# A change to a kernel

A Trainium2 kernel in Tile for eight cores. Each change is traced through the code before it is run; then its result is given, and at the end why.

## The reference

~~~python
import numpy as np
import jax
import jax.numpy as jnp
def _softmax(x, axis=-1):
    return jax.nn.softmax(x, axis=axis)
def _gelu(x):
    return jax.nn.gelu(x, approximate=True)
def _silu(x):
    return jax.nn.silu(x)
def _sigmoid(x):
    return jax.nn.sigmoid(x)
def _layernorm(x, axis=-1, eps=1e-05):
    m = jnp.mean(x, axis=axis, keepdims=True)
    v = jnp.var(x, axis=axis, keepdims=True)
    return (x - m) / jnp.sqrt(v + eps)
def _scatter_add(tgt, idx, src, axis=0):
    return tgt.at[idx].add(src)
def _segment_sum(src, seg, n):
    return jax.ops.segment_sum(src, seg, n)
kernel_name = 'mk_adaln_d1_jaxref_r8_7e6d00'
def setup_float32(seed: int=0):
    np.random.seed(seed)
    _w = jnp.asarray
    def _L0_attn_setup():
        import jax, jax.numpy as jnp
        import numpy as np
        B, S, D = (8, 256, 128)
        EPS = 1e-07
        def _loc_weights(steps):
            idx = jnp.arange(steps)
            location = jnp.abs(idx[None, :] - idx[:, None]).astype(jnp.float32)
            lw = 1.0 / (location + EPS) * (location != 0).astype(jnp.float32)
            return lw
        key = jax.random.key(0)
        kx, kw = jax.random.split(key)
        x = jax.random.normal(kx, (B, S, D), dtype=jnp.float32)
        limit = float(np.sqrt(6.0 / (D + D)))
        W = jax.random.uniform(kw, (D, D), dtype=jnp.float32, minval=-limit, maxval=limit)
        b = jnp.zeros((D,), dtype=jnp.float32)
        return {'x': x, 'W': W, 'b': b}
    _L0_attn_in = _L0_attn_setup()
    def _L0_ffn_setup():
        import jax, jax.numpy as jnp
        import numpy as np
        D_MODEL, D_FF, N_EXPERTS, TOP_K = (128, 512, 8, 2)
        BATCH, SEQ = (2, 256)
        key = jax.random.key(0)
        ks = jax.random.split(key, 10)
        s = 0.02
        return {'x': jax.random.normal(ks[0], (BATCH, SEQ, D_MODEL), jnp.float32), 'Wg': jax.random.normal(ks[1], (D_MODEL, N_EXPERTS), jnp.float32) * s, 'W1': jax.random.normal(ks[2], (N_EXPERTS, D_MODEL, D_FF), jnp.float32) * s, 'b1': jnp.zeros((N_EXPERTS, D_FF), jnp.float32), 'W2': jax.random.normal(ks[3], (N_EXPERTS, D_FF, D_MODEL), jnp.float32) * s, 'b2': jnp.zeros((N_EXPERTS, D_MODEL), jnp.float32), 'Ws1': jax.random.normal(ks[4], (D_MODEL, D_FF), jnp.float32) * s, 'bs1': jnp.zeros((D_FF,), jnp.float32), 'Ws2': jax.random.normal(ks[5], (D_FF, D_MODEL), jnp.float32) * s, 'bs2': jnp.zeros((D_MODEL,), jnp.float32)}
    _L0_ffn_in = _L0_ffn_setup()
    _L0_c = _w((lambda *s: np.random.randn(*s).astype(np.float32) * 0.05)(8, 128))
    _L0_wmod = _w((lambda *s: np.random.randn(*s).astype(np.float32) * 0.05)(128, 6 * 128) * 128 ** (-0.5))
    _d = {'L0_attn_x': _L0_attn_in['x'], 'L0_attn_W': _L0_attn_in['W'], 'L0_attn_b': _L0_attn_in['b'], 'L0_ffn_Wg': _L0_ffn_in['Wg'], 'L0_ffn_W1': _L0_ffn_in['W1'], 'L0_ffn_b1': _L0_ffn_in['b1'], 'L0_ffn_W2': _L0_ffn_in['W2'], 'L0_ffn_b2': _L0_ffn_in['b2'], 'L0_ffn_Ws1': _L0_ffn_in['Ws1'], 'L0_ffn_bs1': _L0_ffn_in['bs1'], 'L0_ffn_Ws2': _L0_ffn_in['Ws2'], 'L0_ffn_bs2': _L0_ffn_in['bs2'], 'L0_c': _L0_c, 'L0_wmod': _L0_wmod}
    _x0 = _d['L0_attn_x']
    _d['L0_attn_x'] = jax.random.normal(jax.random.fold_in(jax.random.key(0), 1), (8, 1024, 128), dtype=_x0.dtype)
    del _x0
    return _d
def reference_float32(L0_attn_x, L0_attn_W, L0_attn_b, L0_ffn_Wg, L0_ffn_W1, L0_ffn_b1, L0_ffn_W2, L0_ffn_b2, L0_ffn_Ws1, L0_ffn_bs1, L0_ffn_Ws2, L0_ffn_bs2, L0_c, L0_wmod):
    def _L0_attn_ref(x, W, b):
        import jax, jax.numpy as jnp
        import numpy as np
        B, S, D = (8, 256, 128)
        EPS = 1e-07
        def _loc_weights(steps):
            idx = jnp.arange(steps)
            location = jnp.abs(idx[None, :] - idx[:, None]).astype(jnp.float32)
            lw = 1.0 / (location + EPS) * (location != 0).astype(jnp.float32)
            return lw
        steps = x.shape[1]
        x_tran = jnp.matmul(x, W) + b
        weights = jnp.einsum('bsd,btd->bst', x_tran, x)
        lw = _loc_weights(steps)
        weights = jnp.exp(jnp.tanh(weights * lw))
        off_diag = 1.0 - jnp.eye(steps, dtype=weights.dtype)
        weights = weights * off_diag
        weights = weights / (jnp.sum(weights, axis=-1, keepdims=True) + EPS)
        return jnp.matmul(weights, x)
    def _L0_ffn_ref(x, Wg, W1, b1, W2, b2, Ws1, bs1, Ws2, bs2):
        import jax, jax.numpy as jnp
        import numpy as np
        D_MODEL, D_FF, N_EXPERTS, TOP_K = (128, 512, 8, 2)
        BATCH, SEQ = (2, 256)
        B, S, D = x.shape
        xf = x.reshape(B * S, D)
        T = B * S
        logits = xf @ Wg
        top_vals, top_idx = jax.lax.top_k(logits, TOP_K)
        top_w = jax.nn.softmax(top_vals, axis=-1)
        combine = jnp.zeros((T, N_EXPERTS), x.dtype).at[jnp.arange(T)[:, None], top_idx].add(top_w)
        h = jax.nn.relu(jnp.einsum('td,edf->tef', xf, W1) + b1)
        sparse = jnp.einsum('te,tef,efd->td', combine, h, W2)
        sparse = sparse + combine @ b2
        shared = jax.nn.relu(xf @ Ws1 + bs1) @ Ws2 + bs2
        out = sparse + shared
        return out.reshape(B, S, D)
    x = L0_attn_x
    mod = (_silu(L0_c) @ L0_wmod).reshape(L0_c.shape[0], 6, 1, -1)
    sa, ca, ga, sb, cb, gb = (mod[:, 0], mod[:, 1], mod[:, 2], mod[:, 3], mod[:, 4], mod[:, 5])
    ga = (2 * (ga >= 0) - 1) * jnp.maximum(jnp.abs(ga), 0.25)
    gb = (2 * (gb >= 0) - 1) * jnp.maximum(jnp.abs(gb), 0.25)
    h = _layernorm(x, axis=-1) * (1 + ca) + sa
    x = x + ga * _L0_attn_ref(h, L0_attn_W, L0_attn_b)
    h = _layernorm(x, axis=-1) * (1 + cb) + sb
    x = x + gb * _L0_ffn_ref(h, L0_ffn_Wg, L0_ffn_W1, L0_ffn_b1, L0_ffn_W2, L0_ffn_b2, L0_ffn_Ws1, L0_ffn_bs1, L0_ffn_Ws2, L0_ffn_bs2)
    return x
_drawn_inputs = setup_float32
def setup_float32(seed=0):
    import zlib
    import numpy as np
    out = dict(_drawn_inputs(seed))
    spreads = {'L0_attn_b': (0.0, 0.8),
     'L0_ffn_b1': (0.0, 0.8),
     'L0_ffn_b2': (0.0, 0.462),
     'L0_ffn_bs1': (0.0, 0.8),
     'L0_ffn_bs2': (0.0, 0.336)}
    factors = {'L0_attn_W': 8.0,
     'L0_ffn_Wg': 2.872,
     'L0_ffn_W1': 5.207,
     'L0_ffn_W2': 4.073,
     'L0_ffn_Ws1': 3.706,
     'L0_ffn_Ws2': 2.849}
    for name, (base, spread) in spreads.items():
        noise = np.random.default_rng([zlib.crc32(name.encode()), seed]).standard_normal(out[name].shape)
        drawn = base * np.exp(spread * noise) if base else spread * noise
        out[name] = jnp.asarray(drawn.astype(out[name].dtype))
    for name, factor in factors.items():
        out[name] = (out[name] * factor).astype(out[name].dtype)
    return out
def setup_inputs():
    return {k: jnp.asarray(v).astype(jnp.bfloat16) for k, v in setup_float32(0).items()}
def reference(**inputs):
    out = reference_float32(**{k: v.astype(jnp.float32) for k, v in inputs.items()})
    return jax.tree.map(lambda v: v.astype(jnp.bfloat16), out)
~~~

## The kernel

This version passes the check below.

~~~python
from contextlib import ExitStack
import ml_dtypes
import numpy as np
import concourse.bass as bass
from concourse import mybir
from concourse.libnrt import (
    PhysicalAddress,
    get_dma_mask_from_physical,
    logical_to_physical_core_id,
)
F32 = mybir.dt.float32
BF = mybir.dt.bfloat16
I32 = mybir.dt.int32
ALU = mybir.AluOpType
AF = mybir.ActivationFunctionType
ET = mybir.EngineType
EIGHT = ("core_a", "core_b", "hbm")
def input_shard_spec():
    return {"L0_attn_x": (EIGHT, None, None), "L0_c": (EIGHT, None)}
def kernel(tc, ins, outs):
    nc = tc.nc
    out = outs[0]
    x, W, b = ins["L0_attn_x"], ins["L0_attn_W"], ins["L0_attn_b"]
    Wg, W1, b1 = ins["L0_ffn_Wg"], ins["L0_ffn_W1"], ins["L0_ffn_b1"]
    W2, b2 = ins["L0_ffn_W2"], ins["L0_ffn_b2"]
    Ws1, bs1 = ins["L0_ffn_Ws1"], ins["L0_ffn_bs1"]
    Ws2, bs2 = ins["L0_ffn_Ws2"], ins["L0_ffn_bs2"]
    c, wmod = ins["L0_c"], ins["L0_wmod"]
    P = 128
    J = 8
    E = 8
    GROUPS = ((0, 2), (2, 2), (4, 2), (6, 2))
    SENDS = ((0, 2), (2, 2), (4, 2), (6, 2))
    NG = len(GROUPS)
    AB = (14.0, 4.0, 2.0, 2.0)
    V, G, A, T = nc.vector, nc.gpsimd, nc.scalar, nc.tensor
    with ExitStack() as st:
        cp = st.enter_context(tc.tile_pool(name="const", bufs=1))
        wk = st.enter_context(tc.tile_pool(name="work", bufs=2))
        dp = st.enter_context(tc.tile_pool(name="dram", bufs=2, space=bass.MemoryType.DRAM))
        ps = st.enter_context(tc.tile_pool(name="psum", bufs=2, space=bass.MemoryType.PSUM))
        A.preload_act_table(AF.Tanh)
        K = 2 * J - 1
        dist = np.abs(8 * (np.arange(P)[:, None, None] - np.arange(P)[None, None, :])
                      - (np.arange(K)[None, :, None] - 7)).astype(np.float32)
        table = np.zeros((P, K + 2, P), np.float32)
        table[:, 2:] = (np.float32(1) / (dist + np.float32(1e-7))) * (dist != 0)
        table[:, 0] = np.eye(P)
        table[:, 1] = -np.eye(P)
        cdram = nc.inline_tensor(table.astype(ml_dtypes.bfloat16), name="loc_table")
        cst = cp.tile([P, K + 2, P], BF, name="cst")
        ident, negI = cst[:, 0, :], cst[:, 1, :]
        xt = cp.tile([P, J, P], BF, name="xt")
        xv = x[0].rearrange("(p j) d -> p j d", j=J)
        ccol = cp.tile([P, 1], BF, name="ccol")
        wm = cp.tile([P, 768], BF, name="wm")
        Wsb = cp.tile([P, P], BF, name="Wsb")
        bcol = cp.tile([P, 1], BF, name="bcol")
        W1r = cp.tile([P, E + 1, 512], BF, name="W1r")
        W2r = cp.tile([P, E + 1, 4, P], BF, name="W2r")
        Wgr = cp.tile([P, E], BF, name="Wgr")
        b1r = cp.tile([P, E + 1, 512], BF, name="b1r")
        b2r = cp.tile([E + 1, P], BF, name="b2r")
        V.memset(b1r[:].rearrange("p e f -> p (e f)").bitcast(I32), 0)
        nc.sync.dma_start(out=xt[:, 0:4, :], in_=xv[:, 0:4, :])
        nc.scalar.dma_start(out=ccol[:], in_=c.rearrange("o d -> d o"), allow_slow_non_contiguous=True)
        nc.sync.dma_start(out=xt[:, 4:8, :], in_=xv[:, 4:8, :])
        nc.scalar.dma_start(out=wm[:], in_=wmod[:, :])
        nc.sync.dma_start(out=cst[:, 0:2, :], in_=cdram[:, 0:2, :])
        nc.scalar.dma_start(out=Wsb[:], in_=W[:, :])
        nc.sync.dma_start(out=cst[:, 2:11, :], in_=cdram[:, 2:11, :])
        nc.scalar.dma_start(out=bcol[:], in_=b.rearrange("(d o) -> d o", o=1), allow_slow_non_contiguous=True)
        nc.sync.dma_start(out=W1r[:, 0, :], in_=Ws1[:, :])
        nc.sync.dma_start(out=W1r[:, 1:5, :], in_=W1[0:4].rearrange("e d f -> d e f"))
        nc.sync.dma_start(out=b1r[P - 1:P, 1:, :], in_=b1.rearrange("(a e) f -> a e f", a=1))
        nc.sync.dma_start(out=b1r[P - 1:P, 0:1, :], in_=bs1.rearrange("(a b f) -> a b f", a=1, b=1))
        nc.sync.dma_start(out=W1r[:, 5:9, :], in_=W1[4:8].rearrange("e d f -> d e f"))
        nc.sync.dma_start(out=Wgr[:], in_=Wg[:, :])
        nc.sync.dma_start(out=cst[:, 11:, :], in_=cdram[:, 11:, :])
        nc.sync.dma_start(out=W2r[:, 0, :, :], in_=Ws2.rearrange("(k f) d -> f k d", f=P))
        nc.sync.dma_start(out=b2r[0:E, :], in_=b2[:, :])
        nc.sync.dma_start(out=b2r[E:E + 1, :], in_=bs2.rearrange("(a f) -> a f", a=1))
        for e in range(0, E, 4):
            nc.sync.dma_start(out=W2r[:, 1 + e:5 + e, :, :].rearrange("f e k d -> f (e k) d"),
                              in_=W2[e:e + 4].rearrange("e (k f) d -> f (e k) d", f=P))
        ones = cp.tile([P, P], F32, name="ones")
        zer = cp.tile([P, P], F32, name="zer")
        V.memset(ones[:], 1.0)
        V.memset(zer[:], 0.0)
        wz = cp.tile([P, 512], BF, name="wz")
        V.memset(wz[:], 0.0)
        mhalf = cp.tile([P, 4], F32, name="mhalf")
        V.memset(mhalf[:], -0.5)
        vt = cp.tile([P, J, P + 1], BF, name="vt")
        V.memset(vt[:, :, P:P + 1], 1.0)
        identf = cp.tile([P, P], F32, name="identf")
        G.affine_select(out=identf[:], in_=ones[:], pattern=[[-1, P]], compare_op=ALU.is_equal,
                        fill=0.0, base=0, channel_multiplier=1)
        M1 = cp.tile([P, P], F32, name="M1")
        G.affine_select(out=M1[:, 0:127], in_=zer[:, 0:127], pattern=[[0, 127]], compare_op=ALU.not_equal,
                        fill=-1.0, base=-127, channel_multiplier=1)
        G.memset(M1[:, 127:128], 0.0)
        G.tensor_tensor(out=M1[:, 0:127], in0=M1[:, 0:127], in1=identf[:, 0:127], op=ALU.add)
        M2 = cp.tile([P, P], F32, name="M2")
        G.tensor_scalar(out=M2[:], in0=identf[:], scalar1=-1.0 / P, scalar2=None, op0=ALU.add)
        iota8 = cp.tile([P, E], F32, name="iota8")
        G.iota(out=iota8[:], pattern=[[1, E]], base=0, channel_multiplier=0,
               allow_small_or_imprecise_dtypes=True)
        n2s, cms = [], []
        for i in range(3):
            n2 = cp.tile([P, 2, P], BF, name=f"n2_{i}")
            V.memset(n2[:, :, P - 1:P], 1.0)
            n2s.append(n2)
            cm = cp.tile([P, 2, E + 2], BF, name=f"cm_{i}")
            V.memset(cm[:], 2.0)
            cms.append(cm)
        def sb(shape, dt, name):
            return cp.tile(shape, dt, name=name)
        th, sl, lo = (sb([P, 1], F32, n) for n in ("th", "sl", "lo"))
        hiB, loB, gvB, AT = (sb([P, P], BF, n) for n in ("hiB", "loB", "gvB", "AT"))
        gbF = sb([P, P], F32, "gbF")
        AG, sbB, saB, sgn = (sb([P, P], F32, n) for n in ("AG", "sbB", "saB", "sgn"))
        gbias = sb([P, E], F32, "gbias")
        gsg, gmg = sb([P, P], F32, "gsg"), sb([P, P], F32, "gmg")
        mc = sb([P, 4], F32, "mc")
        sa_c, ca_c, sb_c, cb_c = (mc[:, i:i + 1] for i in range(4))
        mB, mag = sb([P, 512], F32, "mB"), sb([P, 256], F32, "mag")
        gaB, gbB = mB[:, 256:384], mB[:, 384:512]
        n1 = sb([P, J, P], BF, "n1")
        hT, xT = sb([P, J * P], BF, "hT"), sb([P, J * P], BF, "xT")
        xs, x2 = sb([P, J, P], F32, "xs"), sb([P, J, P], F32, "x2")
        bc32 = sb([P, 1], F32, "bc32")
        every = [sb([P, 8, n, P], BF, f"every{k}") for k, (_, n) in enumerate(SENDS)]
        mine = sb([P, J, P], BF, "mine")
        W1p = sb([P, E + 1, 512], BF, "W1p")
        Wgf, Wg32 = sb([P, E], F32, "Wgf"), sb([P, E], F32, "Wg32")
        sel = sb([E, E, P], BF, "sel")
        HB, YB = 5, 2
        def bank(shape, dt, name, tag="hid"):
            return ps.tile(shape, dt, name=name, tag=tag, bufs={"hid": HB, "y": YB, "av": 1}[tag])
        ops = {}
        def op(key, engs, deps, fn, take=None, give=None, rel=0.0, bonus=0.0):
            ops[key] = dict(engs=engs, deps=list(deps), fn=fn, take=take, give=give or [], rel=rel, bonus=bonus)
        def f_th(_):
            A.activation(out=th[:], in_=ccol[:], func=AF.Tanh, scale=0.5)
        def f_s2(_):
            V.scalar_tensor_tensor(out=sl[:], in0=th[:], scalar=1.0, in1=ccol[:], op0=ALU.add, op1=ALU.mult)
        def f_hl(_):
            A.activation(out=hiB[:], in_=ones[:], func=AF.Identity, scale=sl[:, 0:1])
            A.activation(out=lo[:], in_=hiB[:, 0:1], func=AF.Identity, scale=-1.0, bias=sl[:, 0:1])
            A.activation(out=loB[:], in_=ones[:], func=AF.Identity, scale=lo[:, 0:1])
        op("th", {"A": 0.1}, [], f_th, rel=11.5)
        op("s2", {"V": 0.07}, ["th"], f_s2, bonus=20.0)
        op("hl", {"A": 1.05}, ["s2"], f_hl)
        box = {}
        def f_mcp(_):
            mcp = box["mcp"] = bank([P, 8], F32, "mcp")
            for k, w in enumerate((hiB, loB)):
                for n, j in enumerate((0, 1, 3, 4)):
                    T.matmul(mcp[:, n:n + 1], lhsT=wm[:, j * P:(j + 1) * P], rhs=w[:, 0:1],
                             start=(k == 0 and n == 0), stop=(k == 1 and n == 3), skip_group_check=True)
        op("mcp", {"T": 0.3}, ["hl"], f_mcp, take="hid", rel=12.5)
        def f_mc(_):
            V.tensor_scalar(out=mc[:, 0:4:2], in0=box["mcp"][:, 0:4:2], scalar1=0.5, scalar2=None, op0=ALU.mult)
            V.tensor_scalar(out=mc[:, 1:4:2], in0=box["mcp"][:, 1:4:2], scalar1=0.5, scalar2=1.0, op0=ALU.mult,
                            op1=ALU.add)
            V.tensor_copy(out=bc32[:], in_=bcol[:])
        op("mc", {"V": 0.35}, ["mcp"], f_mc, give=["mcp"])
        def f_mbp(_):
            mbp = box["mbp"] = bank([P, 512], F32, "mbp")
            for n, w in enumerate((hiB, loB)):
                T.matmul(mbp[:, 0:384], lhsT=w[:], rhs=wm[:, 0:384], start=(n == 0), stop=False,
                         skip_group_check=True)
                T.matmul(mbp[:, 384:512], lhsT=w[:], rhs=wm[:, 640:768], start=False, stop=(n == 1),
                         skip_group_check=True)
        op("mbp", {"T": 0.55}, ["hl"], f_mbp, take="hid", rel=12.5)
        def f_mB(_):
            A.activation(out=mB[:], in_=box["mbp"][:], func=AF.Copy, scale=0.5)
            A.activation(out=mag[:], in_=box["mbp"][:, 256:512], func=AF.Abs, scale=0.5)
        op("mB", {"A": 0.76}, ["mbp"], f_mB, give=["mbp"])
        def f_ga(_):
            V.tensor_scalar(out=sgn[:], in0=gaB, scalar1=0.0, scalar2=2.0, op0=ALU.is_ge, op1=ALU.mult)
            V.tensor_scalar(out=mag[:, 0:P], in0=mag[:, 0:P], scalar1=0.25, scalar2=None, op0=ALU.max)
            V.scalar_tensor_tensor(out=gaB, in0=sgn[:], scalar=-1.0, in1=mag[:, 0:P], op0=ALU.add, op1=ALU.mult)
            V.scalar_tensor_tensor(out=gvB[:], in0=mB[:, 128:256], scalar=1.0, in1=gaB, op0=ALU.add, op1=ALU.mult)
        op("ga", {"V": 0.8}, ["mB"], f_ga)
        def f_gb(_):
            G.tensor_scalar(out=gsg[:], in0=gbB, scalar1=0.0, scalar2=2.0, op0=ALU.is_ge, op1=ALU.mult)
            G.tensor_scalar(out=gsg[:], in0=gsg[:], scalar1=-1.0, scalar2=None, op0=ALU.add)
            G.tensor_scalar(out=gmg[:], in0=mag[:, P:2 * P], scalar1=0.25, scalar2=None, op0=ALU.max)
            G.tensor_tensor(out=gbF[:], in0=gsg[:], in1=gmg[:], op=ALU.mult)
        op("gb", {"G": 2.2}, ["mB"], f_gb)
        def f_xs(js):
            def f(_):
                if js[0] == 0:
                    G.tensor_tensor(out=saB[:], in0=mB[:, 0:128], in1=gaB, op=ALU.mult)
                n = len(js)
                G.tensor_tensor(out=xs[:, js[0]:js[0] + n], in0=xt[:, js[0]:js[0] + n],
                                in1=saB[:].unsqueeze(1).to_broadcast([P, n, P]), op=ALU.add)
            return f
        for g, (j0, nj) in enumerate(GROUPS):
            op(f"xs{g}", {"G": 0.37 * nj + (0.4 if g == 0 else 0)}, ["ga"] if g == 0 else ["xs0"],
               f_xs(range(j0, j0 + nj)))
        def f_stats(name, src, n):
            def f(_):
                stt = wk.tile([P, n, 6], F32, name="stt", tag=f"stt{n}")
                mv = box[name, "mv"] = wk.tile([P, n, 2], F32, name="mv", tag=f"mv{n}")
                rs = box[name, "rs"] = wk.tile([P, n], F32, name="rs", tag=f"rs{n}")
                for i, t in enumerate(src):
                    V.bn_stats(out=stt[:, i, :], in_=t)
                for i in range(n):
                    V.bn_aggr(out=mv[:, i, :], in_=stt[:, i, :])
                V.tensor_scalar(out=rs[:], in0=mv[:, :, 1], scalar1=1e-5, scalar2=None, op0=ALU.add)
            return f
        def f_pow(name, n):
            def f(_):
                rs = box[name, "rs"]
                G.tensor_tensor(out=rs[:], in0=rs[:], in1=mhalf[:, 0:n], op=ALU.pow)
            return f
        for h in range(2):
            js = range(4 * h, 4 * h + 4)
            nm = f"ln{h}"
            op(f"bn{h}", {"V": 1.4}, [], f_stats(nm, [xt[:, j, :] for j in js], 4), rel=10.9 + 0.7 * h)
            op(f"pw{h}", {"G": 1.0}, [f"bn{h}"], f_pow(nm, 4))
            def f_nm(_, nm=nm):
                b = box[nm, "nm"] = wk.tile([P, 1], F32, name="nm", tag="nm")
                G.tensor_tensor(out=b[:], in0=box[nm, "mv"][:, 3, 0:1], in1=box[nm, "rs"][:, 3:4], op=ALU.mult)
                G.tensor_scalar(out=b[:], in0=b[:], scalar1=-1.0, scalar2=None, op0=ALU.mult)
            op(f"nm{h}", {"G": 0.3}, [f"pw{h}"], f_nm)
            for i, j in enumerate(js):
                def f_n1(eng, nm=nm, i=i, j=j):
                    if eng == "A":
                        A.activation(out=n1[:, j, :], in_=xt[:, j, :], func=AF.Identity, scale=box[nm, "rs"][:, i:i + 1],
                                     bias=box[nm, "nm"][:, 0:1])
                    else:
                        (V if eng == "V" else G).tensor_scalar(
                            out=n1[:, j, :], in0=xt[:, j, :], scalar1=box[nm, "mv"][:, i, 0:1],
                            scalar2=box[nm, "rs"][:, i:i + 1], op0=ALU.subtract, op1=ALU.mult)
                op(f"ln{h}.{i}", {"A": 0.39} if i == 3 else {"V": 0.22}, [f"nm{h}" if i == 3 else f"pw{h}"], f_n1)
            def f_tp(_, h=h):
                tp = box["tp", h] = bank([P, 4, P], BF, "tp")
                for i in range(4):
                    T.transpose(tp[:, i, :], n1[:, 4 * h + i, :], ident)
            op(f"tp{h}", {"T": 0.3}, [f"ln{h}.{i}" for i in range(4)], f_tp, take="hid", rel=13.0)
            def f_hT(_, h=h):
                A.activation(out=hT[:, 512 * h:512 * h + 512], in_=box["tp", h][:].rearrange("p a b -> p (a b)"),
                             func=AF.Identity, scale=ca_c, bias=sa_c)
            op(f"hT{h}", {"A": 0.66}, [f"tp{h}", "mc"], f_hT, give=[f"tp{h}"])
            def f_vt(eng, h=h):
                (V if eng == "V" else G).tensor_tensor(out=vt[:, 4 * h:4 * h + 4, 0:P], in0=n1[:, 4 * h:4 * h + 4, :],
                                in1=gvB[:].unsqueeze(1).to_broadcast([P, 4, P]), op=ALU.mult)
            op(f"vt{h}", {"V": 0.34, "G": 1.2}, [f"ln{h}.{i}" for i in range(4)] + ["ga"], f_vt)
        for n, (lo_, hi_) in enumerate(((0, 256), (256, 512), (512, 1024))):
            def f_xp(_, n=n, lo_=lo_, hi_=hi_):
                xp = box["xp", n] = bank([P, 512], F32, "xp")
                T.matmul(xp[:, 0:hi_ - lo_], lhsT=Wsb[:], rhs=hT[:, lo_:hi_], start=True, stop=True)
            def f_xT(eng, n=n, lo_=lo_, hi_=hi_):
                if eng == "A":
                    A.activation(out=xT[:, lo_:hi_], in_=box["xp", n][:, 0:hi_ - lo_], func=AF.Identity,
                                 bias=bc32[:, 0:1])
                else:
                    V.tensor_scalar(out=xT[:, lo_:hi_], in0=box["xp", n][:, 0:hi_ - lo_], scalar1=bc32[:, 0:1],
                                    scalar2=None, op0=ALU.add)
            w = (hi_ - lo_) / 1000
            op(f"xp{n}", {"T": w / 1.95}, [f"hT{lo_ // 512}"], f_xp, take="hid", rel=13.5)
            op(f"xT{n}", {"A": w / 1.2 + 0.15, "V": w / 0.96 + 0.15}, [f"xp{n}", "mc"], f_xT, give=[f"xp{n}"])
        ORDER = (0, 3, 1, 2, 6, 4, 5, 8, 7)
        WV = (0, 1, 6, 5)
        def f_AT(_):
            G.tensor_scalar(out=AT[:], in0=M1[:], scalar1=cb_c, scalar2=None, op0=ALU.mult)
            G.tensor_copy(out=AT[:, 127:128], in_=sb_c)
        op("AT", {"G": 0.8}, ["mc"], f_AT)
        def f_AG(_):
            G.tensor_copy(out=Wg32[:], in_=Wgr[:])
            G.tensor_scalar(out=AG[:], in0=M2[:], scalar1=cb_c, scalar2=None, op0=ALU.mult)
            G.tensor_scalar(out=sbB[:], in0=ones[:], scalar1=sb_c, scalar2=None, op0=ALU.mult)
        def f_gw(_):
            gwp = box["gwp"] = bank([P, 2, E], F32, "gwp")
            T.matmul(gwp[:, 0], lhsT=AG[:], rhs=Wg32[:], start=True, stop=True, skip_group_check=True)
            T.matmul(gwp[:, 1], lhsT=sbB[:], rhs=Wg32[:], start=True, stop=True, skip_group_check=True)
        def f_gwf(_):
            V.tensor_copy(out=Wgf[:], in_=box["gwp"][:, 0])
            V.tensor_copy(out=gbias[:], in_=box["gwp"][:, 1])
        op("AG", {"G": 1.6}, ["mc"], f_AG, rel=17.5, bonus=8.0)
        op("gw", {"T": 0.5}, ["AG"], f_gw, take="hid", bonus=8.0)
        op("gwf", {"V": 0.16}, ["gw"], f_gwf, give=["gw"], bonus=8.0)
        for n, e in enumerate(ORDER):
            def f_wp(_, e=e):
                wp = box["wp", e] = bank([P, 512], F32, "wp")
                T.matmul(wp[:], lhsT=AT[:], rhs=W1r[:, e, :], start=True, stop=True)
            rel = 15.5 if e < 5 else 17.5
            op(f"wp{e}", {"T": 0.28}, ["AT"], f_wp, take="hid", rel=rel)
            if e in WV:
                def f_wc(_, e=e):
                    V.tensor_tensor(out=W1p[:, e, :], in0=box["wp", e][:], in1=b1r[:, e, :], op=ALU.add)
                op(f"wc{e}", {"V": 0.6}, [f"wp{e}"], f_wc, give=[f"wp{e}"], rel=17.6)
            else:
                def f_wa(_, e=e):
                    A.copy(out=W1p[:, e, :], in_=box["wp", e][:])
                def f_wb(_, e=e):
                    G.tensor_tensor(out=W1p[96:P, e, :], in0=W1p[96:P, e, :], in1=b1r[96:P, e, :], op=ALU.add)
                op(f"wa{e}", {"A": 0.48}, [f"wp{e}"], f_wa, give=[f"wp{e}"])
                op(f"wc{e}", {"G": 1.1}, [f"wa{e}"], f_wb, rel=17.6)
        op("sel", {"G": 1.0}, [],
           lambda _: G.tensor_copy(out=sel[:], in_=identf[0:E, 0:E].unsqueeze(2).to_broadcast([E, E, P])), rel=14.0)
        PTs, avs, hAs, cTs, cBs, sps, zs = {}, {}, {}, {}, {}, {}, {}
        PB = [1] + [2] * (NG - 1)
        def a_s(g, p):
            j0, nj = GROUPS[g]
            ns, n = 4 // nj, nj * P
            if g not in PTs:
                PTs[g] = wk.tile([P, J, n], BF, name="PT", tag=f"PT{nj}", bufs=3)
            sp = sps[g, p] = bank([P, ns, n], F32, "sp")
            for i in range(ns):
                jt = ns * p + ns - 1 - i
                T.matmul(sp[:, i, :], lhsT=hT[:, jt * P:(jt + 1) * P], rhs=xT[:, j0 * P:j0 * P + n],
                         start=True, stop=True, skip_group_check=True)
        def a_z(g, p):
            j0, nj = GROUPS[g]
            ns, n = 4 // nj, nj * P
            p0 = p - p % PB[g]
            if (g, p0) not in zs:
                zs[g, p0] = wk.tile([P, PB[g] * ns, n], F32, name="z", tag=f"z{nj}{PB[g]}", bufs=3)
            z = zs[g, p0][:, (p - p0) * ns:(p - p0 + 1) * ns, :]
            k0 = j0 - (ns * p + ns - 1) + 7
            base = cst[:, k0 + 2:k0 + 3, :]
            lw = bass.AP(base.tensor, base.offset, [base.ap[0], (P, ns), (1, n)])
            V.tensor_tensor(out=z, in0=sps[g, p][:], in1=lw, op=ALU.mult)
        def a_t(g, p):
            A.activation(out=zs[g, p][:], in_=zs[g, p][:], func=AF.Tanh)
        def a_e(g, p):
            ns = 4 // GROUPS[g][1]
            A.activation(out=PTs[g][:, ns * p:ns * (p + PB[g]), :], in_=zs[g, p][:], func=AF.Exp)
        def a_v(g, ps_):
            j0, nj = GROUPS[g]
            ns = 4 // nj
            if ps_[0] == 0:
                avs[g] = bank([P, nj, P + 1], F32, "av", "av")
                for i in range(nj):
                    T.matmul(avs[g][:, i, :], lhsT=negI, rhs=vt[:, j0 + i, :], start=(i == 0), stop=False,
                             skip_group_check=True)
            for p in ps_:
                for s in range(ns * p, ns * p + ns):
                    jt = 2 * ns * p + ns - 1 - s
                    for i in range(nj):
                        T.matmul(avs[g][:, i, :], lhsT=PTs[g][:, s, i * P:(i + 1) * P], rhs=vt[:, jt, :], start=False,
                                 stop=(s == J - 1 and i == nj - 1), skip_group_check=True)
        def a_x(g):
            j0, nj = GROUPS[g]
            av = avs[g]
            rec = wk.tile([P, nj], F32, name="rec", tag=f"rec{nj}")
            V.tensor_scalar(out=rec[:], in0=av[:, :, P], scalar1=1e-7, scalar2=None, op0=ALU.add)
            V.reciprocal(out=rec[:], in_=rec[:])
            for i in range(nj):
                V.scalar_tensor_tensor(out=x2[:, j0 + i, :], in0=av[:, i, 0:P], scalar=rec[:, i:i + 1],
                                       in1=xs[:, j0 + i, :], op0=ALU.mult, op1=ALU.add)
        def mk(f, *a):
            return lambda _: f(*a)
        for g, (j0, nj) in enumerate(GROUPS):
            npc = 2 * nj
            ns = 4 // nj
            for p in range(npc):
                xk = [f"xT{n}" for n, (a, z) in enumerate(((0, 2), (2, 4), (4, 8))) if j0 < z and a < j0 + nj]
                op(f"s{g}.{p}", {"T": 0.27}, xk + [f"hT{(ns * p) // 4}"], mk(a_s, g, p), take="hid", bonus=AB[g])
                op(f"z{g}.{p}", {"V": 0.6}, [f"s{g}.{p}"], mk(a_z, g, p), give=[f"s{g}.{p}"],
                   rel=14.5 if j0 + nj <= 2 else 18.5, bonus=AB[g])
            for p in range(0, npc, PB[g]):
                w = 0.1 + 0.43 * PB[g]
                op(f"t{g}.{p}", {"A": w}, [f"z{g}.{p + i}" for i in range(PB[g])], mk(a_t, g, p), bonus=AB[g])
                op(f"e{g}.{p}", {"A": w}, [f"t{g}.{p}"], mk(a_e, g, p), bonus=AB[g])
            lastp = npc - PB[g]
            if lastp:
                op(f"v{g}", {"T": 0.27 * lastp + 0.08 * nj}, [f"e{g}.{p}" for p in range(0, lastp, PB[g])] + ["vt0", "vt1"],
                   mk(a_v, g, tuple(range(lastp))), take="av", bonus=AB[g])
            else:
                op(f"v{g}", {"T": 0.0}, ["vt0", "vt1"], lambda _: None, take="av", bonus=AB[g])
            op(f"w{g}", {"T": 0.27 * PB[g]}, [f"v{g}", f"e{g}.{lastp}"], mk(a_v, g, tuple(range(lastp, npc))), bonus=AB[g])
            op(f"x{g}", {"V": 0.6 if nj == 1 else 0.9}, [f"w{g}", f"xs{g}"], mk(a_x, g), give=[f"v{g}"], bonus=AB[g])
        def gate_ops(g):
            b = box
            j0, nj = GROUPS[g]
            js = range(j0, j0 + nj)
            nm = f"g{g}"
            n2, cm = n2s[g % 3][:, 0:nj], cms[g % 3][:, 0:nj]
            B = dict(bonus=AB[g])
            op(f"gs{g}", {"V": 0.25 + 0.27 * nj}, [f"x{g}"], f_stats(nm, [x2[:, j, :] for j in js], nj), **B)
            op(f"gq{g}", {"G": 0.35 + 0.16 * nj}, [f"gs{g}"], f_pow(nm, nj), **B)
            def f_n2(eng):
                for i, j in enumerate(js):
                    (V if eng == "V" else G).tensor_scalar(out=n2[:, i, 0:P - 1], in0=x2[:, j, 0:P - 1], scalar1=b[nm, "mv"][:, i, 0:1],
                                    scalar2=b[nm, "rs"][:, i:i + 1], op0=ALU.subtract, op1=ALU.mult)
            op(f"gn{g}", {"V": 0.26 * nj} if g == 0 else {"V": 0.26 * nj, "G": 0.76 * nj}, [f"gq{g}"], f_n2, **B)
            def f_ht(_):
                ht = b[nm, "ht"] = bank([P, nj, P], BF, "ht")
                for i in range(nj):
                    T.transpose(ht[:, i, :], n2[:, i, :], ident)
            op(f"ht{g}", {"T": 0.07 * nj}, [f"gn{g}"], f_ht, take="hid", **B)
            def f_hA(eng):
                hA = hAs[g] = wk.tile([P, nj * P], BF, name="hA", tag=f"hA{nj}", bufs=3)
                (A.copy if eng == "A" else V.tensor_copy)(out=hA[:], in_=b[nm, "ht"][:].rearrange("p a b -> p (a b)"))
            op(f"gh{g}", {"V": 0.07 + 0.133 * nj, "A": 0.06 + 0.107 * nj}, [f"ht{g}"], f_hA, give=[f"ht{g}"], **B)
            def f_gt(_):
                tp = b[nm, "tp"] = bank([P, nj, P], F32, "tpf")
                for i, j in enumerate(js):
                    T.transpose(tp[:, i, :], x2[:, j, :], identf[:])
            op(f"gt{g}", {"T": 0.15 * nj}, [f"x{g}"], f_gt, take="hid", **B)
            def f_nT(eng):
                nT = b[nm, "nT"] = wk.tile([P, nj, P], F32, name="nT", tag=f"nT{nj}")
                (A.copy if eng == "A" else V.tensor_copy)(out=nT[:], in_=b[nm, "tp"][:])
            op(f"gc{g}", {"A": 0.06 + 0.107 * nj, "V": 0.07 + 0.133 * nj}, [f"gt{g}"], f_nT, give=[f"gt{g}"], **B)
            def f_gp(_):
                gp = b[nm, "gp"] = bank([P, nj, E], F32, "gp")
                for i in range(nj):
                    T.matmul(gp[:, i, :], lhsT=b[nm, "nT"][:, i, :], rhs=Wgf[:], start=True, stop=True,
                             skip_group_check=True)
            op(f"gg{g}", {"T": 0.25 * nj}, [f"gc{g}", "gwf"], f_gp, take="hid", **B)
            def f_mx(_):
                gp = b[nm, "gp"]
                lg = wk.tile([P, nj, E], F32, name="lg", tag=f"lg{nj}")
                for i in range(nj):
                    V.scalar_tensor_tensor(out=lg[:, i, :], in0=gp[:, i, :], scalar=b[nm, "rs"][:, i:i + 1],
                                           in1=gbias[:], op0=ALU.mult, op1=ALU.add)
                mx = wk.tile([P, nj, 8], F32, name="mx", tag=f"mx{nj}")
                for i in range(nj):
                    V.max(out=mx[:, i, :], in_=lg[:, i, :])
                dv = b[nm, "dv"] = wk.tile([P, nj], F32, name="dv", tag=f"dv{nj}")
                V.tensor_tensor(out=dv[:], in0=mx[:, :, 0], in1=mx[:, :, 1], op=ALU.subtract)
                b[nm, "lg"], b[nm, "mx"] = lg, mx
            op(f"gm{g}", {"V": 0.4 + 0.17 * nj}, [f"gg{g}", f"gq{g}"], f_mx, give=[f"gg{g}"], **B)
            def f_th2(_):
                dv = b[nm, "dv"]
                A.activation(out=dv[:], in_=dv[:], func=AF.Tanh, scale=0.5)
            op(f"gd{g}", {"A": 0.12}, [f"gm{g}"], f_th2, **B)
            def f_ix(_):
                ix = b[nm, "ix"] = wk.tile([P, nj, 8], mybir.dt.uint32, name="ix", tag=f"ix{nj}")
                for i in range(nj):
                    V.max_index(out=ix[:, i, :], in_max=b[nm, "mx"][:, i, :], in_values=b[nm, "lg"][:, i, :])
            op(f"gi{g}", {"V": 0.1 + 0.08 * nj}, [f"gm{g}"], f_ix, **B)
            def f_oh(_):
                w, ix = V, b[nm, "ix"]
                c = [wk.tile([P, nj, E], F32, name=f"c{k}", tag=f"c{k}{nj}") for k in range(4)]
                for k in range(2):
                    w.tensor_tensor(out=c[k][:], in0=iota8[:].unsqueeze(1).to_broadcast([P, nj, E]),
                                    in1=ix[:, :, k:k + 1].to_broadcast([P, nj, E]), op=ALU.is_equal)
                w.tensor_tensor(out=c[2][:], in0=c[0][:], in1=c[1][:], op=ALU.subtract)
                w.tensor_tensor(out=c[3][:], in0=c[0][:], in1=c[1][:], op=ALU.add)
                b[nm, "c"] = c
            op(f"go{g}", {"V": 0.45}, [f"gi{g}"], f_oh, **B)
            def f_cm(_):
                c, dv = b[nm, "c"], b[nm, "dv"]
                for i in range(nj):
                    V.scalar_tensor_tensor(out=cm[:, i, 0:E], in0=c[2][:, i, :], scalar=dv[:, i:i + 1], in1=c[3][:, i, :],
                                           op0=ALU.mult, op1=ALU.add)
            op(f"gw{g}", {"V": 0.1 + 0.1 * nj}, [f"gd{g}", f"go{g}"], f_cm, **B)
            def f_ct(_):
                ctp = b[nm, "ctp"] = bank([E + 1, nj, P], BF, "ctp")
                for i in range(nj):
                    T.transpose(ctp[:, i, :], cm[:, i, 0:E + 1], ident)
            op(f"gx{g}", {"T": 0.07 * nj}, [f"gw{g}"], f_ct, take="hid", **B)
            def f_cT(eng):
                cT = cTs[g] = wk.tile([E + 1, nj, P], BF, name="cT", tag=f"cT{nj}", bufs=3)
                if eng == "A":
                    A.activation(out=cT[:], in_=b[nm, "ctp"][:], func=AF.Copy, scale=0.5)
                else:
                    V.tensor_scalar(out=cT[:], in0=b[nm, "ctp"][:], scalar1=0.5, scalar2=None, op0=ALU.mult)
            op(f"gy{g}", {"V": 0.07 + 0.135 * nj, "A": 0.06 + 0.107 * nj}, [f"gx{g}"], f_cT, give=[f"gx{g}"], **B)
            def f_cB(_):
                n = nj * P
                cd = dp.tile([E, n], BF, name="cd", tag=f"cd{nj}")
                cB = cBs[g] = wk.tile([P, E, n], BF, name="cB", tag=f"cB{nj}")
                nc.sync.dma_start(out=cd[:], in_=cTs[g][0:E].rearrange("e a b -> e (a b)"))
                nc.sync.dma_start(out=cB[:].rearrange("p e t -> p (e t)"),
                                  in_=cd[:].rearrange("(o e) t -> o (e t)", o=1).to_broadcast([P, E * n]))
            op(f"cB{g}", {"S": 6.2}, [f"gy{g}"], f_cB, **B)
        PEB = {0: 2}
        for g in range(NG):
            gate_ops(g)
        hcs, hds, ys = {}, {}, {}
        def f_cb(g, es):
            def f(_):
                nj = GROUPS[g][1]
                cb = box["cb", g, es] = bank([P, 4 // nj, nj * P], F32, "cb")
                for i, e in enumerate(es):
                    T.matmul(cb[:, i, :], lhsT=sel[:, e - 1, :], rhs=cTs[g][0:E].rearrange("e a b -> e (a b)"),
                             start=True, stop=True, skip_group_check=True)
            return f
        def f_hc(g, es):
            def f(eng):
                nj = GROUPS[g][1]
                n, m = nj * P, 4 // nj
                hc = wk.tile([P, m, n], BF, name="hc", tag=f"hc{nj}", bufs=8)
                w = V if eng == "V" else G
                if ("cb", g, es) in box:
                    w.tensor_tensor(out=hc[:], in0=hAs[g][:].unsqueeze(1).to_broadcast([P, m, n]),
                                    in1=box["cb", g, es][:], op=ALU.mult)
                for i, e in enumerate(es):
                    if ("cb", g, es) not in box:
                        w.tensor_tensor(out=hc[:, i, :], in0=hAs[g][:], in1=cBs[g][:, e - 1, :], op=ALU.mult)
                    hcs[g, e] = hc[:, i, :]
            return f
        def f_m1(g, u):
            def f(_):
                e, fs = UNITS[g][u]
                nj = GROUPS[g][1]
                hc = hAs[g][:] if e == 0 else hcs[g, e]
                hp = box["hp", g, u] = bank([P, len(fs), nj * P], F32, "hp")
                for i, k in enumerate(fs):
                    T.matmul(hp[:, i, :], lhsT=W1p[:, e, k * P:(k + 1) * P], rhs=hc, start=True, stop=True,
                             skip_group_check=True)
            return f
        def f_re(g, u):
            def f(eng):
                hp = box["hp", g, u]
                hd = hds[g, u] = wk.tile(list(hp.shape), BF, name="hd", tag=f"hd{GROUPS[g][1]}", bufs=12)
                if eng == "A":
                    A.activation(out=hd[:], in_=hp[:], func=AF.Relu)
                else:
                    V.tensor_scalar(out=hd[:], in0=hp[:], scalar1=0.0, scalar2=None, op0=ALU.max)
            return f
        def f_m2(g, u):
            def f(_):
                e, fs = UNITS[g][u]
                nj = GROUPS[g][1]
                if u == 0:
                    ys[g] = bank([P, nj, P], F32, "y", "y")
                y, hd = ys[g], hds[g, u]
                for i, k in enumerate(fs):
                    for a in range(nj):
                        T.matmul(y[:, a, :], lhsT=hd[:, i, a * P:(a + 1) * P], rhs=W2r[:, e, k, :],
                                 start=(u == 0 and i == 0 and a == 0), stop=False, skip_group_check=True)
                if u == len(UNITS[g]) - 1:
                    for a in range(nj):
                        T.matmul(y[:, a, :], lhsT=cTs[g][:, a, :], rhs=b2r[:], start=False, stop=(a == nj - 1),
                                 skip_group_check=True)
            return f
        def f_yg(g):
            def f(_):
                nj = GROUPS[g][1]
                t = box["yg", g] = wk.tile([P, nj, P], F32, name="yg", tag=f"yg{nj}")
                V.tensor_tensor(out=t[:], in0=ys[g][:], in1=gbF[:].unsqueeze(1).to_broadcast([P, nj, P]), op=ALU.mult)
            return f
        def f_out(g):
            def f(eng):
                j0, nj = GROUPS[g]
                (V if eng == "V" else G).tensor_tensor(out=mine[:, j0:j0 + nj, :], in0=box["yg", g][:],
                                                       in1=x2[:, j0:j0 + nj, :], op=ALU.add)
            return f
        UNITS = [[(e, tuple(range(k, k + 4 // nj))) for e in ORDER for k in range(0, 4, 4 // nj)] for _, nj in GROUPS]
        prev = None
        for g, (j0, nj) in enumerate(GROUPS):
            m = 4 // nj
            sets = [ORDER[i:i + m] for i in range(1, E + 1, m)]
            for n, es in enumerate(sets):
                k = f"{g}.{es[0]}"
                if n < PEB.get(g, 0):
                    op(f"cb{k}", {"T": 0.27}, [f"gy{g}", "sel"], f_cb(g, es), take="hid", bonus=AB[g])
                    op(f"hc{k}", {"V": 0.6}, [f"cb{k}", f"gh{g}"], f_hc(g, es), give=[f"cb{k}"], bonus=AB[g])
                else:
                    op(f"hc{k}", {"G": 1.24, "V": 0.45} if g == 0 else {"G": 1.24}, [f"cB{g}", f"gh{g}"], f_hc(g, es), bonus=AB[g])
            last = len(UNITS[g]) - 1
            for u, (e, fs) in enumerate(UNITS[g]):
                d = [f"wc{e}", f"gh{g}" if e == 0 else f"hc{g}.{[es for es in sets if e in es][0][0]}"]
                d2 = [f"r{g}.{u}"]
                if prev:
                    d.append("m" + prev)
                    d2.append("n" + prev)
                prev = f"{g}.{u}"
                op("m" + prev, {"T": 0.27}, d, f_m1(g, u), take="hid")
                op("r" + prev, {"A": 0.48, "V": 0.6}, ["m" + prev], f_re(g, u), give=["m" + prev])
                op("n" + prev, {"T": 0.27}, d2, f_m2(g, u), take="y" if u == 0 else None)
            op(f"y{g}", {"V": 0.07 + 0.135 * nj}, [f"n{g}.{last}", "gb"], f_yg(g), give=[f"n{g}.0"], bonus=4.0)
            op(f"o{g}", {"V": 0.07 + 0.135 * nj} if g == NG - 1 else {"G": 0.1 + 0.3 * nj}, [f"y{g}"], f_out(g))
        ov = out.rearrange("r (p j) d -> p r j d", j=J)
        def phys(node, r):
            return logical_to_physical_core_id(r, node, trn_type="TRN2")
        def send(cc, k):
            j0, nj = SENDS[k]
            own = mine[:, j0:j0 + nj, :]
            for arm in tc.SwitchCoreId([ET.Pool, ET.SP], n=256):
                r = arm.logical % 8
                node = arm.node_id_4
                first = arm.logical - r
                root = phys(node, first)
                if r == 0:
                    inc = sum(bin(get_dma_mask_from_physical(phys(node, first + s), root)).count("1")
                              for s in range(1, 8))
                    nc.sync.dma_start(out=ov[:, 0, j0:j0 + nj, :], in_=own)
                    if k == 0:
                        cc.wait_entry_barrier(synchronizes=[t[:] for t in every])
                    cc.wait_inc(cc.sems[k], inc, acquire=[every[k][:]])
                    nc.sync.dma_start(out=ov[:, 1:8, j0:j0 + nj, :].rearrange("p r j d -> p r (j d)"),
                                      in_=every[k][:, 1:8].rearrange("p r j d -> p r (j d)"))
                else:
                    pa = PhysicalAddress.from_phys(root, node_id=node)
                    cc.remote_dma(every[k][:, r].rearrange("p a b -> p (a b)"), own.rearrange("p a b -> p (a b)"),
                                  remote_sem=cc.sems[k], pid=pa.pnc, routing_id=pa.rid,
                                  dma_engine_mask=get_dma_mask_from_physical(arm.pa.phys, root))
        for k, (j0, nj) in enumerate(SENDS):
            op(f"send{k}", {"G": 1.0}, [f"o{g}" for g in range(NG) if j0 <= GROUPS[g][0] < j0 + nj],
               lambda _, k=k: send(cc, k))
        SCHEDULE = """
        bn0:V th:A s2:V bn1:V pw0:G hl:A nm0:G ln0.0:V *10 mbp:T pw1:G ln0.1:V ln0.3:A ln0.2:V mcp:T mB:A tp0:T mc:V
        nm1:G ln1.0:V AT:G ln1.1:V ln1.3:A ln1.2:V ga:V hT0:A *2 tp1:T sel:G wp3:T hT1:A vt0:V xp0:T xp1:T wp0:T xT0:V
        vt1:G xT1:A xp2:T wc0:V wa3:A s0.0:T s0.1:T xT2:A z0.0:V s0.2:T xs0:G s0.3:T z0.1:V s1.0:T t0.0:A s1.1:T z0.2:V
        wc3:G s1.2:T t0.1:A z1.0:V e0.0:A s1.3:T z1.1:V xs1:G t0.2:A wp2:T e0.1:A z0.3:V xs2:G wp1:T e0.2:A z1.2:V
        s2.0:T AG:G t0.3:A z1.3:V v0:T e0.3:A wc1:V t1.0:A s2.1:T z2.0:V xs3:G w0:T gw:T x0:V t1.2:A gb:G s2.2:T s2.3:T
        gwf:V gs0:V e1.0:A gt0:T gc0:V e1.2:A z2.1:V *1 v1:T gq0:G z2.2:V gg0:T wa2:A gn0:V w1:T t2.0:A wc2:G gm0:V
        ht0:T wp4:T gh0:A wp6:T gi0:V gd0:A m0.0:T wa4:A x1:V m0.1:T e2.0:A wp8:T wc4:G go0:V gs1:V wa8:A *1 v2:T r0.0:A
        gw0:V gt1:T gq1:G r0.1:A z2.3:V gx0:T n0.0:T gy0:A gc1:V wp5:T gn1:G t2.2:A wc6:V cb0.3:T cB0:S cb0.2:T hc0.3:V
        gg1:T e2.2:A n0.1:T hc0.2:V wc8:G ht1:T m0.2:T gm1:V gh1:A m0.3:T r0.2:A w2:T gi1:V gd1:A m0.4:T r0.3:A go1:V
        n0.2:T r0.4:A m0.5:T gw1:V wp7:T r0.5:A wc5:V m0.6:T gx1:T wa7:A n0.3:T gy1:V m0.7:T r0.6:A n0.4:T x2:V wc7:G
        m0.8:T r0.7:A n0.5:T m0.9:T r0.8:A s3.0:T gt2:T r0.9:A cB1:S hc0.4:V hc0.8:G s3.1:T gc2:A n0.6:T z3.0:V s3.2:T
        m0.10:T z3.1:V n0.7:T r0.10:A m0.11:T s3.3:T z3.2:V t3.0:A gg2:T z3.3:V n0.8:T m0.12:T r0.11:V e3.0:A n0.9:T
        m0.13:T r0.12:V n0.10:T m0.14:T t3.2:A n0.11:T r0.13:V m0.15:T n0.12:T r0.14:V m0.16:T e3.2:A v3:T r0.15:V
        n0.13:T r0.16:V m0.17:T hc1.3:G w3:T r0.17:A gs2:V n0.14:T m1.0:T x3:V n0.15:T gq2:G r1.0:A m1.1:T n0.16:T
        r1.1:A hc1.2:G m1.2:T gm2:V n0.17:T r1.2:A m1.3:T n1.0:T gi2:V m1.4:T gd2:A gn2:G r1.3:A n1.1:T go2:V m1.5:T
        r1.4:A n1.2:T gw2:V m1.6:T r1.5:A gs3:V gx2:T n1.3:T gy2:A m1.7:T r1.6:V n1.4:T gq3:G cB2:S r1.7:A m1.8:T y0:V
        n1.5:T r1.8:A hc1.4:G m1.9:T gn3:V n1.6:T r1.9:A gt3:T n1.7:T gc3:A ht2:T hc1.8:G n1.8:T gh2:A m1.10:T ht3:T
        m1.11:T r1.10:A gh3:V gg3:T o0:G r1.11:V m1.12:T n1.9:T gm3:V r1.12:A m1.13:T send0:G n1.10:T r1.13:A m1.14:T
        gi3:V n1.11:T gd3:A go3:V r1.14:A m1.15:T n1.12:T r1.15:A gw3:V m1.16:T n1.13:T r1.16:A m1.17:T n1.14:T hc2.3:G
        r1.17:A gx3:T m2.0:T gy3:V n1.15:T r2.0:A m2.1:T cB3:S n1.16:T hc2.2:G r2.1:A m2.2:T n1.17:T r2.2:A m2.3:T y1:V
        n2.0:T r2.3:A hc2.4:G m2.4:T n2.1:T r2.4:A m2.5:T n2.2:T r2.5:A m2.6:T hc2.8:G n2.3:T r2.6:A m2.7:T n2.4:T
        r2.7:A m2.8:T n2.5:T o1:G r2.8:A m2.9:T n2.6:T r2.9:A send1:G m2.10:T n2.7:T r2.10:A m2.11:T n2.8:T r2.11:A
        m2.12:T n2.9:T r2.12:A m2.13:T hc3.3:G n2.10:T r2.13:A m2.14:T n2.11:T r2.14:A m2.15:T n2.12:T hc3.2:G r2.15:A
        m2.16:T n2.13:T r2.16:A m2.17:T n2.14:T hc3.4:G r2.17:A m3.0:T n2.15:T r3.0:A m3.1:T n2.16:T r3.1:A m3.2:T
        hc3.8:G n2.17:T r3.2:A m3.3:T y2:V n3.0:T r3.3:A m3.4:T o2:G n3.1:T r3.4:A m3.5:T n3.2:T r3.5:A send2:G m3.6:T
        n3.3:T r3.6:A m3.7:T n3.4:T r3.7:A m3.8:T n3.5:T r3.8:A m3.9:T n3.6:T r3.9:A m3.10:T n3.7:T r3.10:A m3.11:T
        n3.8:T r3.11:A m3.12:T n3.9:T r3.12:A m3.13:T n3.10:T r3.13:A m3.14:T n3.11:T r3.14:A m3.15:T n3.12:T r3.15:A
        m3.16:T n3.13:T r3.16:A m3.17:T n3.14:T r3.17:A n3.15:T n3.16:T n3.17:T y3:V o3:V send3:G
        """
        with tc.collective(replica_groups=[list(range(8))], shared_outs=[t[:] for t in every], sems=len(SENDS)) as cc:
            wbank = bank([P, 512], F32, "warm", "y")
            todo = set(ops)
            with tc.manual_schedule(engines={ET.PE, ET.Activation, ET.DVE, ET.Pool}):
                for word in SCHEDULE.split():
                    if word[0] == "*":
                        for _ in range(int(word[1:])):
                            T.matmul(wbank[:], lhsT=wz[:, 0:P], rhs=wz[:], start=True, stop=True)
                        continue
                    key, eng = word.split(":")
                    todo.remove(key)
                    ops[key]["fn"](eng)
            assert not todo, todo
~~~

## The check

Each version is built for the chip and then run in the instruction-level simulator with its race detector on. The run must end, and the outputs must be finite and agree with the reference within bounds. A version can fail by a data race, a semaphore race, a deadlock, NaN or inf, wrong values, a read of memory that it has not written, or a refusal by the build. The simulator fills memory that was never written with NaN and refuses most reads of bytes that still belong to an earlier tile. Tile gives a tile its slot at its first write; tiles of one tag take their slots in the order in which the code first writes them, while other ready work may be reordered; a deadlock over slots is found when the kernel is built.

## Change 1, to the kernel above

~~~diff
--- before.py
+++ after.py
@@ -61,7 +61,8 @@
         Wgr = cp.tile([P, E], BF, name="Wgr")
         b1r = cp.tile([P, E + 1, 512], BF, name="b1r")
         b2r = cp.tile([E + 1, P], BF, name="b2r")
-        V.memset(b1r[:].rearrange("p e f -> p (e f)").bitcast(I32), 0)
+        bz = b1r[:].rearrange("p e f -> p (e f)").bitcast(I32)
+        G.memset(bz[:, 0:1280], 0)
         nc.sync.dma_start(out=xt[:, 0:4, :], in_=xv[:, 0:4, :])
         nc.scalar.dma_start(out=ccol[:], in_=c.rearrange("o d -> d o"), allow_slow_non_contiguous=True)
         nc.sync.dma_start(out=xt[:, 4:8, :], in_=xv[:, 4:8, :])
@@ -93,6 +94,7 @@
         V.memset(mhalf[:], -0.5)
         vt = cp.tile([P, J, P + 1], BF, name="vt")
         V.memset(vt[:, :, P:P + 1], 1.0)
+        V.memset(bz[:, 1280:], 0)
         identf = cp.tile([P, P], F32, name="identf")
         G.affine_select(out=identf[:], in_=ones[:], pattern=[[-1, P]], compare_op=ALU.is_equal,
                         fill=0.0, base=0, channel_multiplier=1)
@@ -573,6 +575,7 @@
         ov = out.rearrange("r (p j) d -> p r j d", j=J)
         def phys(node, r):
             return logical_to_physical_core_id(r, node, trn_type="TRN2")
+        RECV = ((), (0,), (1, 2), (3,))
         def send(cc, k):
             j0, nj = SENDS[k]
             own = mine[:, j0:j0 + nj, :]
@@ -585,11 +588,13 @@
                     inc = sum(bin(get_dma_mask_from_physical(phys(node, first + s), root)).count("1")
                               for s in range(1, 8))
                     nc.sync.dma_start(out=ov[:, 0, j0:j0 + nj, :], in_=own)
-                    if k == 0:
-                        cc.wait_entry_barrier(synchronizes=[t[:] for t in every])
-                    cc.wait_inc(cc.sems[k], inc, acquire=[every[k][:]])
-                    nc.sync.dma_start(out=ov[:, 1:8, j0:j0 + nj, :].rearrange("p r j d -> p r (j d)"),
-                                      in_=every[k][:, 1:8].rearrange("p r j d -> p r (j d)"))
+                    for i in RECV[k]:
+                        i0, ni = SENDS[i]
+                        if i == 0:
+                            cc.wait_entry_barrier(synchronizes=[t[:] for t in every])
+                        cc.wait_inc(cc.sems[i], inc, acquire=[every[i][:]])
+                        nc.sync.dma_start(out=ov[:, 1:8, i0:i0 + ni, :].rearrange("p r j d -> p r (j d)"),
+                                          in_=every[i][:, 1:8].rearrange("p r j d -> p r (j d)"))
                 else:
                     pa = PhysicalAddress.from_phys(root, node_id=node)
                     cc.remote_dma(every[k][:, r].rearrange("p a b -> p (a b)"), own.rearrange("p a b -> p (a b)"),
~~~

### Trace

**Step 1. The diff, hunk by hunk.**
- Hunk 1: the zeroing of all of `b1r` on the Vector engine becomes `bz`, an int32 view of `b1r`, plus `G.memset(bz[:, 0:1280], 0)` in the same place, on GpSimd.
- Hunk 2: `V.memset(bz[:, 1280:], 0)` is added after the `vt` ones column, below the whole list of input DMAs.
- Hunk 3: a tuple `RECV = ((), (0,), (1, 2), (3,))` is added, indexed by send number.
- Hunk 4: the root's entry barrier, `wait_inc` and copy-out become a loop over `RECV[k]`. They touch `cc.sems[0..3]`, `every[0..3]` and `ov[:, 1:8]`.

**Step 2. Size and legality of the view.**
`b1r` is `[P, E + 1, 512]` in bf16: 9 × 512 = 4608 elements, or 9216 bytes, in each partition. As int32 that is 2304 words.
`bz[:, 0:1280]` is bytes 0 to 5119, that is bf16 columns 0 to 2559, and 2560 / 512 = 5, so it covers `e` = 0..4.
`bz[:, 1280:]` is 1024 words, bytes 5120 to 9215, so it covers `e` = 5..8.
Both parts cover all 128 partitions and start on a multiple of 4 bytes. Memset on GpSimd into SBUF is an ordinary operation, and no PSUM is involved. The union is the whole tile with no gap, so no byte of `b1r` is left unwritten.

**Step 3. Who else writes `b1r`, and where in program order?**
The writers, in the order of the code after the change, are:
1. `G.memset(bz[:, 0:1280], 0)`: `e` 0..4, partitions 0..127.
2. `nc.sync.dma_start(out=b1r[P - 1:P, 1:, :], in_=b1.rearrange(...))`: partition 127, `e` 1..8.
3. `nc.sync.dma_start(out=b1r[P - 1:P, 0:1, :], in_=bs1...)`: partition 127, `e` 0.
4. `V.memset(bz[:, 1280:], 0)`: `e` 5..8, partitions 0..127.

Question: does the fourth writer overlap the second? Partition 127, `e` 5..8, bytes 5120 to 9215 belong to both. In the earlier code the single memset stood above both DMAs, so the biases landed on top of the zeros. Now the zeros for `e` 5..8 come after the biases.

Could the memset run first because it has no dependence on the load? Tile tracks write-after-write through the access history of the tile, in the order in which the code traces the instructions. The later memset therefore waits on the DMA's completion. That removes any race, and it also fixes the final content: partition 127 of `e` 5..8 is zero. Nothing below reloads it; the remaining uses of `b1r` are reads.

**Step 4. Who reads those bytes?**
Expert 0 is the shared one, and slot `e` holds routed expert `e - 1`, as `W1r[:, 1:5]` taking `W1[0:4]` shows. Slots 5..8 are thus routed experts 4..7.

First trip of `ORDER`, `e` = 0: 0 is in `WV = (0, 1, 6, 5)`, so `V.tensor_tensor(out=W1p[:, e, :], in0=box["wp", e][:], in1=b1r[:, e, :], op=ALU.add)` adds row 127 from the first half, which still holds `bs1`. This slot is right.
`e` = 3: GpSimd adds `b1r[96:P, 3, :]`, where row 127 holds `b1[2]`. Right.
`e` = 6, a middle trip: the Vector add takes `b1r[:, 6, :]`, now all zeros instead of `b1[5]` in row 127.
`e` = 5: also on Vector, also zeros.
`e` = 8 and 7, the last trips: the GpSimd add over partitions 96..127 also adds zeros.

So `W1p[127, e, :]` for four experts holds only the product of `AT`'s last column with `W1r`, which is the `sb` shift without `b1`.

**Step 5. Does row 127 matter, and is `b1` nonzero?**
`n2` has its column `P - 1` set to 1.0 and `f_n2` writes only `0:P - 1`. After the transpose, row 127 of `hA` is therefore one, and row 127 of `W1p` acts as the bias.
`setup_float32` redraws `'L0_ffn_b1': (0.0, 0.8)`, that is 0.8 × standard normal noise, so `b1` is far from zero.

Scale: `W1` has standard deviation about 0.02 × 5.207 = 0.104. Over 128 normalised inputs the pre-activation has a spread near 1.18, against a bias of 0.8. Losing the bias shifts a hidden unit by roughly 0.5. Through 512 units of `W2` (spread near 0.08) that is about 0.9 per output. The gate weight is about one half and `gb` has magnitude about 0.25, which leaves errors around 0.1 on an output of order one. Most tokens pick at least one of experts 4..7 among their top two. The bounds are not printed, but an error near ten percent over most rows is not rounding.

**Step 6. Hazards around the moved memsets.**
GpSimd's first part precedes the DMAs, which Tile makes wait for it; GpSimd runs no earlier work. The Vector memset waits on a sync-queue DMA and so holds back Vector's setup work behind it, such as the `n2s` and `cms` memsets. That DMA depends on the GpSimd memset only, which waits for no Vector work, so no cycle forms. The cost is time.

**Step 7. The receive loop.**
Root, `r == 0`, `k` = 0: `RECV[0]` is empty, so only the own copy-out is issued.
`k` = 1: `i` = 0, entry barrier, then `wait_inc(cc.sems[0], inc)` and copy from `every[0]` to columns 0..1.
`k` = 2: `i` = 1, then `i` = 2, with `sems[1]` and `sems[2]`, columns 2..3 and 4..5.
`k` = 3: `i` = 3, columns 6..7.
Every semaphore is waited for once, with the same `inc` as before, and each `every[i]` is acquired before its copy. The barrier still precedes the first wait, and all of `ov[:, 1:8]` is written. `i0` and `ni` come from `SENDS[i]`, so the indices follow the receive and not `k`.

Can the later barrier deadlock? Senders reach `send0` by their own work, and the root reaches `send1` by its own (`o1`). How the barrier works inside `cc` is not printed, but no printed line makes the root's reaching `send1` depend on a peer's progress past the barrier. No new fault shows here.

**Step 8. Weighing.**
The certain finding is step 3: on any schedule that respects Tile's write order, the biases of experts 4..7 are overwritten by zeros. The values stay finite, the bytes are written, and the accesses are ordered, so a race, an unwritten read and NaN are not expected. The receive rewrite looks sound. The forecast is that the run ends with finite outputs that miss the reference.

Verdict before the run: it gives wrong values (chance of passing: 3 in 100).

### Result

The version gave wrong values.

~~~text
AssertionError: relative error 1.122104e-01 > 2e-2
assert 0.11221040753957735 < 0.02
~~~

## Trying a fix

Step 3 found it: the memset of `bz[:, 1280:]` follows the `b1` load and clears row 127 of slots 5..8. The lost biases give 0.1122 against 2e-2. Ending the late memset at partition 126 spares that row and keeps its place.

~~~diff
--- before.py
+++ after.py
@@ -95,5 +95,5 @@
         vt = cp.tile([P, J, P + 1], BF, name="vt")
         V.memset(vt[:, :, P:P + 1], 1.0)
-        V.memset(bz[:, 1280:], 0)
+        V.memset(bz[0:P - 1, 1280:], 0)
         identf = cp.tile([P, P], F32, name="identf")
         G.affine_select(out=identf[:], in_=ones[:], pattern=[[-1, P]], compare_op=ALU.is_equal,
~~~

Row 127 of slots 5..8 is written in full by the `b1` load, and partitions 0 to 126 of the same columns by the late memset, so no byte is left unwritten and the two writes are disjoint. The first half is zeroed before both bias loads, as it was. A memset over 127 partitions starts at partition 0, which should be legal. The run reached the comparison, so a second fault in the receive loop is unlikely. Chance of passing: 95 in 100.

The patched version passed the check.

The pass confirms that the biases of slots 5 to 8 now survive, and that the late memset may stay in place when it leaves out partition 127; the patched version was not run on a chip. The patch cures the fault without added order and gives up no part of the change. The `RECV` loop was never run alone; it passed in the simulator as part of the patched version.

## Why change 1 failed

The rule is from the code together with Tile's tracking of writes after writes: of two overlapping writes, the one traced later lands last and sets the content. Before the change, the single memset of `b1r` stood above both bias loads, so that same order put the biases on top of the zeros. A chip would be harmed as well, because the program itself orders the zeros last (not run).

The trace in hindsight. Step 3 decided it, with step 4 following the zeros into `W1p` and step 5 showing that row 127 is live. Recounted: 2304 words, split at slot 5; 0.02 × 5.207 = 0.104, times √128 is 1.18; √512 × 0.5 × 0.081 is about 0.9, then × 0.5 × 0.25 about 0.11, near the measured error, though the trace's figure is an estimate. Step 6's claim that the late memset holds back `n2s` and `cms` is a guess, since Tile may reorder ready work. Step 7 rested on the unprinted body of `cc`. There `cc.wait_inc` by default only declares the count and holds no engine; the later read of `every[i]` is what waits. The patched version keeps the `RECV` loop and passed, so in the simulator that doubt closes, while nothing is shown for a chip.

To carry over. When a zero fill is split or moved, check each part's element and partition range against every partial load of the same tile, and confirm that each fill is traced before any load it overlaps, or leaves out the loaded part.
